# A change to a kernel

A Trainium2 kernel in raw Bass. Each change is traced through the code before it is run; then its result is given, and at the end why.

## The inputs

From the reference program:

~~~python
kernel_name = 'mk_macaron_d2_jaxref_r8_692c98'
~~~

The reference program's inputs, by name, type and shape:

~~~text
L0_attn_x: float32 [4, 1024, 128]
L0_attn_Wi: float32 [128, 128]
L0_attn_bi: float32 [128]
L0_attn_Wh: float32 [128, 128]
L0_attn_bh: float32 [128]
L0_ffn_w_up: float32 [512, 128]
L0_ffn_w_down: float32 [128, 512]
L1_attn_guidance_trajectories: float32 [64, 128]
L1_ffn_attn_mask: bool [512, 512]
L1_ffn_Wg: float32 [128, 16]
L1_ffn_Wq: float32 [16, 128, 64]
L1_ffn_bq: float32 [16, 64]
L1_ffn_Wkv: float32 [16, 128, 128]
L1_ffn_bkv: float32 [16, 128]
L1_ffn_Wo: float32 [16, 64, 128]
L1_ffn_bo: float32 [128]
L1_ffn_ln_g: float32 [128]
L1_ffn_ln_b: float32 [128]
~~~

## The kernel

This version passes the check below. Parts that the changes do not touch are left out, as marked.

~~~python
import math
from contextlib import ExitStack
import concourse.bass as bass
from concourse import mybir
fp32 = mybir.dt.float32
fp16 = mybir.dt.float16
bf16 = mybir.dt.bfloat16
ALU = mybir.AluOpType
ACT = mybir.ActivationFunctionType
P = 128
BATCH = 4
TIME = 1024
D = 128
FF = 512
BLOCKS = FF // P
STEPS = P // BATCH
TILES = TIME * BATCH // P
GUIDES = 64
WINDOW = 8
LN_EPS = 1e-5
RMS_EPS = 1e-8
MAG_EPS = 1e-6
WSUM_EPS = 1e-8
GUIDE = 0.4
HALF_MAX = 65504.0
LO = 2048.0
def build(nc, x, wup_t, wdown_t, wi_t, wh_t, b_i, b_h, guides, ln_g, ln_b, ident32, ident16, diag_mask,
          window_mats, window_eps, out):
    ctx = ExitStack()
    with ctx:
        def sb(name, shape, dt=fp32):
            return ctx.enter_context(nc.sbuf_tensor(name, shape, dt))
        def bank(name, dt=fp32):
            return ctx.enter_context(nc.psum_tensor(name, [P, 512], dt))
        def sem(name):
            return ctx.enter_context(nc.semaphore(name))
        X = sb("X", [P, TILES * D])
        up_w = sb("up_w", [P, FF], fp16)
        down_w = sb("down_w", [P, BLOCKS * D], fp16)
        wh_parts = sb("wh_parts", [P, 3, P], bf16)
        wh_low = sb("wh_low", [P, P], fp16)
        wi_parts = sb("wi_parts", [P, 3, P], bf16)
        bias = sb("bias", [1, P])
        bias_rows = sb("bias_rows", [P, P], bf16)
        ones16 = sb("ones16", [P, P], bf16)
        ones32 = sb("ones32", [P, P])
        id32 = sb("id32", [P, P])
        id16 = sb("id16", [P, P], fp16)
# ... lines 49 to 59 left out
        w32 = sb("w32", [P, 2, FF])
        wtmp = sb("wtmp", [P, 2, FF])
        wsign = sb("wsign", [P, 2, FF])
        absum = sb("absum", [P, 2])
        warm = sb("warm", [P, 1])
        thr = sb("thr", [P, 2])
# ... lines 66 to 68 left out
        rbias1 = sb("rbias1", [1, 2, P])
# ... lines 70 to 77 left out
        guess = [sb(f"guess{i}", [P, P], fp16) for i in range(2)]
        h_lo = [sb(f"h_lo{i}", [P, P], fp16) for i in range(2)]
        h_near = [sb(f"h_near{i}", [P, P], fp16) for i in range(2)]
        xi16 = sb("xi16", [P, P], fp16)
        F = {}
# ... lines 83 to 93 left out
        xn = sb("xn", [P, D])
        xn_hi, xn_lo = sb("xn_hi", [P, P], fp16), sb("xn_lo", [P, P], fp16)
# ... lines 96 to 125 left out
        Z = [bank("Z0"), bank("Z1")]
        HF = bank("HF")
        U = [bank("U0"), bank("U1")]
        ZP = bank("ZP")
        DN = bank("DN")
        TA = bank("TA")
        T, A, T_pre = TA[:, 0:P], TA[:, 2 * P:2 * P + D + 1], DN[:, 0:P]
        S = {}
# ... lines 134 to 148 left out
        z_ready, h_ready, hlo_ready = S["z"], S["h"], S["hlo"]
        near_ready, zp_ready, guess_ready = S["near"], S["zp"], S["guess"]
        block = ctx.enter_context(nc.Block())
        def after(eng, name, n):
            if isinstance(n, int) and n <= 0:
                return
            eng.wait_ge(S[name], n)
        def tile_of(t):
            return X[:, bass.ds(t * D, D)]
        def stages(r, only=None):
            if only:
                return tuple(only == s for s in ("pre", "first", "traj", "last"))
            if isinstance(r, int):
                return (r + 1 < TILES, 0 <= r - 1 < TILES, 0 <= r - 2 < TILES, 0 <= r - 3 < TILES)
            return True, True, True, True
        def after_recurrence():
            third_last_end = {1: 1, 3: 6.1, 4: 9.1, 5: 9.15, 6: 9.2, 7: 9.3, 8: 44.6, 9: 44.7, 10: 44.8}
            second_last = {0: 1.1, 2: 2.05, 3: 2.1, 4: 3.1, 5: 6.05, 7: 1.2, 8: 7.5, 12: 8.5, 13: 8.6, 14: 12.5, 15: 18.5,
                           16: 18.6, 17: 18.7, 18: 25.1, 19: 25.2, 20: 31, 22: 34.2, 24: 36.1, 26: 36.2, 27: 40.5,
                           28: 41.3, 29: 43.5, 30: 44.5, 31: 55.2}
            second_last_end = {0: 41.45, 1: 55.5, 3: 57.1, 4: 59.2, 5: 61.6, 6: 59.35, 7: 59.5, 8: 59.6, 9: 68.5,
                               10: 68.6}
            final = {13: 41.1, 14: 41.2, 16: 43, 15: 43.6, 17: 46, 18: 55.1, 19: 41.4, 21: 49.5, 31: 59.1}
            final_end = {1: 59.25, 2: 59.3}
            placed = [(k, TILES, "first", k) for k in range(STEPS)]
            for k in range(STEPS):
                placed.append((third_last_end.get(k, k), TILES, "last", k))
                placed.append((second_last.get(k, k), TILES, "traj", k))
                placed.append((second_last_end.get(k, 60 + k), TILES + 1, "last", k))
                placed.append((final.get(k, k + (31 if k <= 10 else 29)), TILES + 1, "traj", k))
                placed.append((final_end.get(k, 60 + k), TILES + 2, "last", k))
            rank = {(TILES, "first"): 0, (TILES, "last"): 1, (TILES, "traj"): 2, (TILES + 1, "last"): 3,
                    (TILES + 1, "traj"): 4, (TILES + 2, "last"): 5}
            return [(r, stage, k) for _, r, stage, k in sorted(placed, key=lambda e: (e[0], rank[e[1], e[2]]))]
        def mixed(r):
            return DN[:, 0:P] if r == TILES else x2[1 - r % 2][:]
        def post_T(r):
            return ZP[:, 0:P] if isinstance(r, int) and r == TILES else T
        def down_bank(s, n):
            if s == "pre":
                return DN
            return Z[1] if isinstance(n, int) and n == TILES else U[0]
        def gram_bank(s, n):
            if s == "pre":
                return Z[1] if n == 1 else DN
            return DN if n == TILES else down_bank(s, n)
        def step_of(r):
            if isinstance(r, int) and r >= TILES:
                return (Z[0] if r == TILES else U[1])[:, 0:P]
            return diff[:]
        def is_last(r):
            return isinstance(r, int) and r == TILES + 1
        def scores(r, width, stage):
            if is_last(r):
                return (HF if stage == 1 else Z[1])[:, 0:width]
            return A[:, 0:width]
        def unit_bank(r):
            return DN[:, 0:P] if r == TILES + 1 else T
        def pre_count(r):
            return min(r + 2, TILES) if isinstance(r, int) else r + 2
# ... lines 209 to 247 left out
            def iteration(r, par):
                for k in range(STEPS):
                    moves(r, par, k)
# ... lines 251 to 256 left out
        def _(pool):
# ... lines 258 to 288 left out
            def g_low(s, n, half):
                f = F[s]
                after(pool, s + f"g{half}", n)
                b = slice(2 * half, 2 * half + 2)
                nc.gpsimd.tensor_tensor(
                    f["g_parts"][:, b, 1, :], f["g"][:, half * 256:half * 256 + 256].rearrange("p (b c) -> p b c", b=2),
                    f["g_parts"][:, b, 0, :], ALU.subtract).then_inc(S[s + f"glo{half}"], 1)
            def root(dst, src, exponent, need, made, n):
                after(pool, need, n)
                nc.gpsimd.tensor_tensor(dst, src, exponent, ALU.pow).then_inc(S[made], 1)
            def fill(r, par, k, only=None):
                pre, first, traj, last = stages(r, only)
                n_pre, n_a, n_b, n_c = r + 2, r, r - 1, r - 2
                if r < 0 and k == 23:
                    root(F["pre"]["sd"][:], F["pre"]["mv"][:, :, 1], p_half[:], "premv", "presd", 4)
                if r == 0 and k == 3:
                    root(F["pre"]["sd"][:], F["pre"]["mv"][:, :, 1], p_half[:], "premv", "presd", 6)
                if r >= 0 and k == 21 and r + 3 < TILES:
                    root(F["pre"]["sd"][:], F["pre"]["mv"][:, :, 1], p_half[:], "premv", "presd", 2 * r + 8)
# ... lines 308 to 364 left out
            def iteration(r, par):
                for k in range(STEPS):
                    fill(r, par, k)
# ... lines 368 to 372 left out
        def _(act):
            def step(r, par, k):
                cols = slice(BATCH * k, BATCH * k + BATCH)
                if not (r == 0 and k == 0):
                    act.wait_ge(z_ready, r * STEPS + k)
                nc.scalar.activation(HF[:, cols], Z[par][:, cols], ACT.Tanh).then_inc(h_ready, 1)
                nc.scalar.activation(h_near[par][:, cols], Z[par][:, cols], ACT.Tanh).then_inc(near_ready, 1)
            def foresee(r, par, k):
                cols = slice(BATCH * k, BATCH * k + BATCH)
                first = r == 0 and k == 0
                if first:
                    act.wait_ge(S["xi16"], 1)
                else:
                    act.wait_ge(zp_ready, r * STEPS + (k + 1))
                nc.scalar.activation(guess[par][:, cols], (Z[par] if first else ZP)[:, cols],
                                     ACT.Tanh).then_inc(guess_ready, 1)
            def high(dst, src, need, made, n, scale=1.0):
                after(act, need, n)
                nc.scalar.activation(dst, src, ACT.Copy, scale=scale).then_inc(S[made], 1)
            def gelu_high(s, n, half, told):
                after(act, s + f"up{half}", n)
                done = nc.scalar.activation(F[s]["g_parts"][:, 2 * half:2 * half + 2, 0, :],
                                            U[half][:, 0:256].rearrange("p (b c) -> p b c", b=2), ACT.Gelu)
                if told:
                    done.then_inc(S[s + "ghi"], 1)
            def gelu_full(s, n, half):
                nc.scalar.activation(F[s]["g"][:, half * 256:half * 256 + 256], U[half][:, 0:256],
                                     ACT.Gelu).then_inc(S[s + f"g{half}"], 1)
            def fill(r, par, k, only=None):
                pre, first, traj, last = stages(r, only)
                n_pre, n_a, n_b, n_c = r + 2, r, r - 1, r - 2
                if k == 0 and r == -1:
                    act.wait_ge(S["in_up"], 16)
                    nc.scalar.activation(wtmp[:, 0, :], w32[:, 0, :], ACT.Abs,
                                         accum_out=absum[:, 0:1]).then_inc(S["abs"], 1)
                    nc.scalar.activation(wsign[:, 0, :], w32[:, 0, :], ACT.Sign).then_inc(S["sign"], 1)
                    act.wait_ge(S["in_down"], 16)
                    nc.scalar.activation(wtmp[:, 1, :], w32[:, 1, :], ACT.Abs,
                                         accum_out=absum[:, 1:2]).then_inc(S["abs_down"], 1)
                if k == 3 and pre:
                    high(F["pre"]["a_hi"][:], T_pre, "prexsT", "prea_hi", n_pre)
                if k == 3 and r == -1:
                    nc.scalar.activation(wsign[:, 1, :], w32[:, 1, :], ACT.Sign).then_inc(S["sign"], 1)
                if k == 7 and pre:
                    gelu_high("pre", n_pre, 0, r == -1)
                if k == 8 and first:
# ... lines 419 to 424 left out
                    gelu_high("pre", n_pre, 1, r == -1)
                if k == 11 and pre:
                    gelu_full("pre", n_pre, 1)
                if k == 12 and traj:
                    after(act, "diff", n_b)
                    nc.scalar.activation(sq_junk[:], step_of(r), ACT.Square, accum_out=mag2[:]).then_inc(S["mag2"], 1)
                if k == 14 and traj and is_last(r):
# ... lines 432 to 447 left out
                if k == 20 and traj and is_last(r):
                    after(act, "dots", n_b)
                    after(act, "imag", n_b)
                    nc.scalar.activation(th[:, 0:GUIDES], HF[:, 0:GUIDES], ACT.Tanh, scale=imag[:]).then_inc(S["th"], 1)
                if k == 20 and traj and not is_last(r):
                    after(act, "dots", n_b)
                    nc.scalar.activation(th[:], scores(r, P, 1), ACT.Tanh).then_inc(S["th"], 1)
                if k == 25 and pre:
                    high(xn_hi[:], T, "xnT", "xnhi", n_pre)
                if k == 27 and traj and is_last(r):
                    high(ex32[:], ZP[0:GUIDES, 0:P], "exT", "exhi", 1)
                if k == 27 and traj and not is_last(r):
# ... lines 460 to 462 left out
            def turn(r, par, k):
                fill(r, par, k)
                n, side = (r, par) if k + 1 < STEPS else (r + 1, 1 - par)
                if 0 <= n < TILES:
                    foresee(n, side, (k + 1) % STEPS)
                    step(n, side, (k + 1) % STEPS)
# ... lines 469 to 476 left out
        def _(dve):
            def step(r, par, k):
                cols = slice(BATCH * k, BATCH * k + BATCH)
                dve.wait_ge(h_ready, r * STEPS + (k + 1))
                nc.vector.tensor_tensor(h_lo[par][:, cols], HF[:, cols], guess[par][:, cols],
                                        ALU.subtract).then_inc(hlo_ready, 1)
            def stats(bn, src, made):
                nc.vector.bn_stats(bn[:, 0:6], src).then_inc(S[made], 1)
            def aggr(dst, src, need, made, n):
                after(dve, need, n)
                nc.vector.bn_aggr(dst, src).then_inc(S[made], 1)
            def aggr_pair(f, made, part, n):
                after(dve, made[:-2] + "bn", n)
                nc.vector.bn_aggr(f["mv"][:, part, :], f["bn"][:, 0:9 if part else 6]).then_inc(S[made], 1)
            def normalise(dst, src, mean, scale, need, made, n):
                after(dve, need, n)
                nc.vector.tensor_scalar(dst, src, mean, scale, ALU.subtract, ALU.mult).then_inc(S[made], 1)
            def gained(dst, src, mv, need, made, n):
                after(dve, need, n)
                nc.vector.scalar_tensor_tensor(dst, src, mv[:, 0:1], half_g[:], ALU.subtract,
                                               ALU.mult).then_inc(S[made], 1)
            def low(dst, src, hi, need, made, n):
                after(dve, need, n)
                nc.vector.tensor_tensor(dst, src, hi, ALU.subtract).then_inc(S[made], 1)
            def window_den(total, e_col):
                nc.vector.tensor_tensor(wden[:], total, weps[:, e_col:e_col + 1], ALU.max).then_inc(S["wden"], 1)
            def window_rec(n):
                after(dve, "wden", n)
                nc.vector.reciprocal(wrec[:], wden[:]).then_inc(S["wrec"], 1)
            def window_scale(n):
                after(dve, "wrec", n)
                nc.vector.tensor_tensor(wscale[:], wrec[:], gscale[:], ALU.mult).then_inc(S["wscale"], 1)
            def ffn_den(s, n):
                f = F[s]
                after(dve, s + "sd", n)
                nc.vector.scalar_tensor_tensor(f["den"][:], f["sd"][:, 1:2], RMS_EPS, f["sd"][:, 0:1],
                                               ALU.mult, ALU.add).then_inc(S[s + "den"], 1)
            def ffn_scale(s, n):
                f = F[s]
                after(dve, s + "den", n)
                nc.vector.reciprocal(f["scale"][:], f["den"][:]).then_inc(S[s + "scale"], 1)
            def g_low(s, n, half):
                f = F[s]
                after(dve, s + f"g{half}", n)
                b = slice(2 * half, 2 * half + 2)
                nc.vector.tensor_tensor(
                    f["g_parts"][:, b, 1, :], f["g"][:, half * 256:half * 256 + 256].rearrange("p (b c) -> p b c", b=2),
                    f["g_parts"][:, b, 0, :], ALU.subtract).then_inc(S[s + f"glo{half}"], 1)
            def sum_squares(s, n):
                f = F[s]
                after(dve, s + "gram", n)
                nc.vector.scalar_tensor_tensor(f["junk"][:], gram_bank(s, n)[:, P:3 * P], 1.0, dmask[:], ALU.mult, ALU.mult,
                                               accum_out=f["ss"][:]).then_inc(S[s + "ss"], 1)
            def out_den(s, n):
                f = F[s]
                after(dve, s + "rms", n)
                nc.vector.tensor_scalar(f["rden"][:], f["rms"][:], 2.0 / math.sqrt(FF), 2.0 * RMS_EPS,
                                        ALU.mult, ALU.add).then_inc(S[s + "rden"], 1)
            def out_scale(s, n):
                f = F[s]
                after(dve, s + "rden", n)
                nc.vector.reciprocal(f["rs"][:], f["rden"][:]).then_inc(S[s + "rs"], 1)
            def ffn_out(s, n, dst, res):
                f = F[s]
                after(dve, s + "rs", n)
                if s == "pre" and n == 1 or s == "post" and n == TILES:
                    dve.wait_ge(S["down"], 1 if s == "pre" else 2)
                nc.vector.scalar_tensor_tensor(dst, down_bank(s, n)[:, 0:P], f["rs"][:], res, ALU.mult,
                                               ALU.add).then_inc(S[s + "y"], 1)
            def fill(r, par, k, only=None):
# ... lines 547 to 551 left out
                if r < 0:
# ... lines 553 to 561 left out
                        normalise(fp["xs"][:], tile_of(0), fp["mv"][:, 0, 0:1], fp["scale"][:], "prescale", "prexs", 1)
                    if k == 6:
                        low(fp["a_lo"][:], T_pre, fp["a_hi"][:], "prea_hi", "prea_lo", 1)
                    if k == 9:
                        thresholds(1)
                        down_weights(0)
                        g_low("pre", 1, 0)
                    if k == 10:
                        g_low("pre", 1, 1)
                        down_weights(1)
                    if k == 18:
                        split_high()
                        split_rest(0)
                    if k == 21:
                        dve.wait_ge(S["in_x1"], 16)
                        stats(fp["bn"], tile_of(1), "prebn")
                        split_rest(1)
                    if k == 22:
                        aggr_pair(fp, "premv", 0, 2)
                        split_rest(2)
                        aggr_pair(fp, "premv", 1, 2)
                    if k == 25:
                        ffn_den("pre", 2)
                        ffn_scale("pre", 2)
                    if k == 27:
                        normalise(fp["xs"][:], tile_of(1), fp["mv"][:, 0, 0:1], fp["scale"][:], "prescale", "prexs", 2)
                if r == 0:
                    if k == 1:
                        stats(fp["bn"], tile_of(2), "prebn")
                    if k == 2:
                        aggr_pair(fp, "premv", 0, 3)
                        aggr_pair(fp, "premv", 1, 3)
                if r == TILES - 1:
# ... lines 595 to 709 left out
                        ffn_out("pre", n_pre, x1[1 - par][:], tile_of(r + 1))
# ... lines 711 to 728 left out
                if k == 25 and here:
                    sum_squares("post", n_a)
                if k == 26:
                    if pre:
                        low(xn_lo[:], T, xn_hi[:], "xnhi", "xnlo", n_pre)
                    if traj and is_last(r):
                        g = slice(0, GUIDES)
                        after(dve, "rec0", n_b)
# ... lines 737 to 756 left out
                if k == 28:
                    if here and r == TILES:
                        after(dve, "x2", r)
                    if here:
                        ffn_out("post", n_a, x3[:], x2[pa][:])
                    if pre:
                        after(dve, "xi", n_pre)
                        nc.vector.tensor_scalar(xi16[:], Z[1 - par][:, 0:P], HALF_MAX, -HALF_MAX, ALU.min,
                                                ALU.max).then_inc(S["xi16"], 1)
                if k == (28 if r == TILES else 29) and traj and not is_last(r):
                    after(dve, "infl", n_b)
                    nc.vector.reciprocal(rsum[:], scores(r, D + 1, 1)[:, D:D + 1]).then_inc(S["rsum"], 1)
# ... lines 769 to 794 left out
                    window_rec(n_c)
                if k == 2 and last and r == TILES + 2:
                    window_scale(n_c)
            def residual(p, n):
                after(dve, "n1t", n)
                after(dve, "n1r", n)
                nc.vector.scalar_tensor_tensor(x4[p][:], N1["t"][:], N1["r"][:], N1["xb"][:], ALU.mult,
                                               ALU.add).then_inc(S["x4"], 1)
            def second_last_first(r, par, k):
                if k == 23:
# ... lines 805 to 819 left out
            def turn(r, par, k):
                if r == -1:
                    first_tile(k)
                prepare_guides(r, k)
                fill(r, par, k)
                n, side = (r, par) if k + 1 < STEPS else (r + 1, 1 - par)
                if 0 <= n < TILES:
                    step(n, side, (k + 1) % STEPS)
            def thresholds(i):
                dve.wait_ge(S["thr_sum"], i + 1)
                nc.vector.tensor_scalar(thr[:, i:i + 1], (A, HF)[i][:, 0:1], 0.5 / (FF * D), None,
                                        ALU.mult).then_inc(S["thr"], 1)
            def up_weights():
                dve.wait_ge(S["sign"], 1)
                dve.wait_ge(S["thr"], 1)
                for c in (slice(0, FF // 2), slice(FF // 2, FF)):
                    nc.vector.scalar_tensor_tensor(up_w[:, c], wtmp[:, 0, c], thr[:, 0:1], wsign[:, 0, c], ALU.is_gt,
                                                   ALU.mult).then_inc(S["tern"], 1)
            def down_weights(half):
                dve.wait_ge(S["sign"], 2)
                dve.wait_ge(S["thr"], 2)
                c = slice(half * FF // 2, half * FF // 2 + FF // 2)
                nc.vector.scalar_tensor_tensor(down_w[:, c], wtmp[:, 1, c], thr[:, 1:2], wsign[:, 1, c], ALU.is_gt,
                                               ALU.mult).then_inc(S["tern"], 1)
            def split_high():
                dve.wait_ge(S["in_b1"], 32)
                nc.vector.tensor_tensor(bias[:], rbias1[0:1, 0, :], rbias1[0:1, 1, :], ALU.add).then_inc(S["tern"], 1)
                dve.wait_ge(S["in_r"], 32)
                nc.vector.tensor_scalar(wh_low[:], rw32[:, 1, :], HALF_MAX, -HALF_MAX, ALU.min,
                                        ALU.max).then_inc(S["tern"], 1)
                for i, w in enumerate((wi_parts, wh_parts)):
                    nc.vector.tensor_copy(w[:, 0, :], rw32[:, i, :]).then_inc(S["split"], 1)
            def split_rest(part):
                for i, w in enumerate((wi_parts, wh_parts)):
                    dve.wait_ge(S["split"], 2 * part + 1 + i)
                    if part == 0:
                        nc.vector.tensor_tensor(rtmp[:, i, :], rw32[:, i, :], w[:, 0, :],
                                                ALU.subtract).then_inc(S["split"], 1)
                    if part == 1:
                        nc.vector.tensor_copy(w[:, 1, :], rtmp[:, i, :]).then_inc(S["split"], 1)
                    if part == 2:
                        nc.vector.tensor_tensor(w[:, 2, :], rtmp[:, i, :], w[:, 1, :],
                                                ALU.subtract).then_inc(S["tern"], 1)
            def first_tile(k):
                if k == 0:
                    dve.wait_ge(S["in_x0"], 16)
                if k == 5:
                    thresholds(0)
                    up_weights()
                if k == 16:
                    dve.wait_ge(S["in_mask"], 16)
            def prepare_guides(r, k):
# ... lines 872 to 942 left out
        def _(pe):
            def mm(dst, stationary, moving, start, stop):
                return nc.tensor.matmul(dst, stationary, moving, start=start, stop=stop, skip_group_check=True)
            def loaded(dst, stationary, moving, start, stop):
                return nc.tensor.add_instruction(mybir.InstMatmult(
                    name=nc.get_next_instruction_name(), start_tensor_calc=start, stop_tensor_calc=stop,
                    ldweights=False, bass_skip_group_check=True, tile_size=(P, P), tile_position=(0, 0),
                    engine=nc.tensor.engine, ins=[nc.tensor.lower_ap(moving), nc.tensor.lower_ap(stationary)],
                    outs=[nc.tensor.lower_ap(dst)]))
            def before(par, k):
                end = BATCH * k if k else P
                return par if k else 1 - par, slice(end - BATCH, end)
            def input_copy(r, k):
                if r == 0:
                    pe.wait_ge(S["xi16"], 1)
                else:
                    pe.wait_ge(guess_ready, r * STEPS)
                return mm(ZP[:, 0:P], id16[:], xi16[:], True, False)
            def ahead_step(r, par, k):
                cols = slice(BATCH * k, BATCH * k + BATCH)
                side, last = before(par, k)
                nc.tensor.ldweights(wh_low[:])
                pe.wait_ge(near_ready, r * STEPS + k)
                loaded(ZP[:, cols], wh_low[:], h_near[side][:, last], False, True).then_inc(zp_ready, 1)
                for part in (2, 1, 0):
                    mm(Z[par][:, cols], wh_parts[:, part, :], guess[side][:, last], False, False)
            def low_step(r, par, k):
                cols = slice(BATCH * k, BATCH * k + BATCH)
                side, last = before(par, k)
                if k == 11 and r >= 1:
                    after(pe, "preg0", min(r + 2, TILES))
                nc.tensor.ldweights(wh_low[:])
                pe.wait_ge(hlo_ready, r * STEPS + k)
                loaded(Z[par][:, cols], wh_low[:], h_lo[side][:, last], False, True).then_inc(z_ready, 1)
            def up(s, n, i):
                half, part, second = i // 4, i // 2 % 2, i % 2
                b = 2 * half + second
                if s == "post" and i == 4:
                    after(pe, "preg1", min(n + 2, TILES))
                if i in (0, 2):
                    after(pe, s + ("a_lo" if part else "a_hi"), n)
                a = F[s]["a_lo" if part else "a_hi"]
                last = mm(U[half][:, second * P:second * P + P], up_w[:, b * P:b * P + P], a[:],
                          i % 4 == 0, part == 1)
                if i in (3, 7):
                    last.then_inc(S[s + f"up{half}"], 1)
            def down(s, n, i):
                b, part = i // 2, i % 2
                if i in (0, 4):
                    after(pe, s + f"glo{i // 4}", n)
                mm(down_bank(s, n)[:, 0:P], F[s]["g_parts"][:, b, part, :], down_w[:, b * D:b * D + D], i == 0, i == 7)
            def gram(s, b, opens=True):
                g = F[s]["g_parts"]
                last = mm(down_bank(s, 0)[:, P:3 * P], g[:, b, 0, :], g[:, b, :, :].rearrange("p a c -> p (a c)"),
                          opens and b == 0, b == BLOCKS - 1)
                if b == BLOCKS - 1:
                    last.then_inc(S[s + "gram"], 1)
            def down_and_gram(s, n):
                g, d, q = F[s]["g_parts"], down_bank(s, n), gram_bank(s, n)
                def products(half, part, which):
                    for b in (2 * half, 2 * half + 1):
                        if which == "down":
                            done = mm(d[:, 0:P], g[:, b, part, :], down_w[:, b * D:b * D + D], b + part == 0, False)
                        else:
                            done = mm(q[:, (1 + part) * P:(2 + part) * P], g[:, b, 0, :], g[:, b, part, :],
                                      b + part == 0, False)
                    return done
# ... lines 1010 to 1015 left out
                after(pe, s + "ghi", 2)
                products(1, 0, "gram")
                if s == "pre":
                    pe.wait_ge(S["tern"], 3)
                    products(0, 0, "down")
                after(pe, s + "glo0", n)
                products(0, 1, "gram")
# ... lines 1023 to 1026 left out
                after(pe, s + "glo1", n)
                products(1, 1, "gram").then_inc(S[s + "gram"], 1)
                if s == "pre":
                    pe.wait_ge(S["tern"], 4)
                    products(1, 0, "down")
                else:
                    products(0, 1, "down")
                products(1, 1, "down").then_inc(S["down"], 1)
            def transpose(src, need, n, made, dst):
                after(pe, need, n)
                nc.tensor.transpose(dst, src, id32[:]).then_inc(S[made], 1)
            def biases(par):
                mm(Z[1 - par][:, 0:P], bias_rows[:], ones16[:], True, False)
            def first_biases(i):
                mm(Z[i][:, 0:P], bias[:], ones32[0:1, :], True, False)
            def input_product(n, par, i):
                if i in (0, 3):
                    after(pe, "xnlo" if i else "xnhi", n)
                w, a = [(wi_parts[:, 2, :], xn_hi[:]), (wi_parts[:, 1, :], xn_hi[:]), (wi_parts[:, 0, :], xn_hi[:]),
                        (wi_parts[:, 1, :], xn_lo[:]), (wi_parts[:, 0, :], xn_lo[:])][i]
                last = mm(Z[1 - par][:, 0:P], w, a, False, False)
                if i == 4:
                    last.then_inc(S["xi"], 1)
            def fill(r, par, k, only=None):
                pre, first, traj, last = stages(r, only)
# ... lines 1052 to 1153 left out
                    gram("post", 2 * halves.index(k), r < TILES - 1)
                    gram("post", 2 * halves.index(k) + 1)
                if r == -1 and k == 19:
                    pe.wait_ge(S["tern"], 5)
                    pe.wait_ge(S["press"], 1)
                    first_biases(0)
                    first_biases(1)
                if k == 24 and pre:
                    if r in (0, 1):
                        pe.wait_ge(S["gprep"], 18 if r else 6)
                    transpose(xn[:], "xn", r + 2, "xnT", T)
                if k == 26 and pre:
                    if r == -1:
                        pe.wait_ge(S["tern"], 8)
                    for i in range(4):
                        input_product(r + 2, par, i)
                if k == 27 and pre:
                    input_product(r + 2, par, 4)
                if k == 26 and traj and is_last(r):
                    after(pe, "ex", r - 1)
                    nc.tensor.transpose(ZP[0:GUIDES, 0:P], ex[:, 0:GUIDES], id32[:]).then_inc(S["exT"], 1)
                if k == 28 and traj and is_last(r):
                    after(pe, "exhi", r - 1)
                    mm(scores(r, D, 1), ex32[:], gval[:], True, True).then_inc(S["infl"], 1)
                    after(pe, "glo", 1)
                    gates = (gate_hi[:], gate_lo[:], v_hi[1 - par][:, D:D + 1], v_lo[1 - par][:, D:D + 1])
# ... lines 1180 to 1182 left out
                if k == 28 and traj and not is_last(r):
                    after(pe, "exlo", r - 1)
                    infl = scores(r, D + 1, 1)
                    mm(infl, ex_hi[:], guide_val[:, 0, :], True, False)
                    mm(infl, ex_hi[:], guide_val[:, 1, :], False, False)
                    mm(infl, ex_lo[:], guide_val[:, 0, :], False, True).then_inc(S["infl"], 1)
                if r == -1 and k in (1, 3):
                    i = k // 3
                    pe.wait_ge(S["abs_down" if i else "abs"], 1)
                    mm((A, HF)[i][:, 0:1], ones32[:], absum[:, i:i + 1], True, True).then_inc(S["thr_sum"], 1)
                if r == 0 and k == 9:
                    pe.wait_ge(S["gprep"], 3)
                    nc.tensor.transpose(A[0:1, 0:GUIDES], gsm[:, 1:2], id32[0:GUIDES, 0:GUIDES]).then_inc(S["gpe"], 1)
                if r == 0 and k == 16:
                    pe.wait_ge(S["gprep"], 5)
# ... lines 1198 to 1224 left out
    for to in range(STEPS):
# ... lines 1226 to 1243 left out
def kernel(**inputs):
# ... lines 1245 to 1269 left out
    args = [nc.dram_tensor(n, a.shape, mybir.dt.from_np(a.dtype), kind="ExternalInput").ap() for n, a in arrays.items()]
    out = nc.dram_tensor("result", (TIME * BATCH, D), fp32, kind="ExternalOutput").ap()
# ... lines 1272 to 1276 left out
~~~

## The check

Each version is built for the chip and then run in the instruction-level simulator with its race detector on. The run must end, and the outputs must be finite and agree with the reference within bounds. A version can fail by a data race, a semaphore race, a deadlock, NaN or inf, wrong values, a read of memory that it has not written, or a refusal by the build. The simulator fills memory that was never written with NaN and refuses most reads of bytes that still belong to an earlier tile.

## Change 1, to the kernel above

~~~diff
--- before.py
+++ after.py
@@ -16,6 +16,8 @@
 STEPS = P // BATCH
 TILES = TIME * BATCH // P
 GUIDES = 64
+SOON = 8
+FIRST = SOON * BATCH
 WINDOW = 8
 LN_EPS = 1e-5
 RMS_EPS = 1e-8
@@ -162,13 +164,13 @@
                 return (r + 1 < TILES, 0 <= r - 1 < TILES, 0 <= r - 2 < TILES, 0 <= r - 3 < TILES)
             return True, True, True, True
         def after_recurrence():
-            third_last_end = {1: 1, 3: 6.1, 4: 9.1, 5: 9.15, 6: 9.2, 7: 9.3, 8: 44.6, 9: 44.7, 10: 44.8}
+            third_last_end = {1: 1, 3: 6.1, 4: 9.1, 5: 9.15, 6: 9.2, 7: 9.3, 8: 40.4, 9: 41.15, 10: 41.2}
             second_last = {0: 1.1, 2: 2.05, 3: 2.1, 4: 3.1, 5: 6.05, 7: 1.2, 8: 7.5, 12: 8.5, 13: 8.6, 14: 12.5, 15: 18.5,
                            16: 18.6, 17: 18.7, 18: 25.1, 19: 25.2, 20: 31, 22: 34.2, 24: 36.1, 26: 36.2, 27: 40.5,
                            28: 41.3, 29: 43.5, 30: 44.5, 31: 55.2}
             second_last_end = {0: 41.45, 1: 55.5, 3: 57.1, 4: 59.2, 5: 61.6, 6: 59.35, 7: 59.5, 8: 59.6, 9: 68.5,
                                10: 68.6}
-            final = {13: 41.1, 14: 41.2, 16: 43, 15: 43.6, 17: 46, 18: 55.1, 19: 41.4, 21: 49.5, 31: 59.1}
+            final = {13: 41.1, 14: 41.2, 16: 43, 15: 43.45, 17: 55.05, 18: 55.1, 19: 41.4, 21: 49.5, 31: 59.1}
             final_end = {1: 59.25, 2: 59.3}
             placed = [(k, TILES, "first", k) for k in range(STEPS)]
             for k in range(STEPS):
@@ -188,6 +190,10 @@
             if s == "pre":
                 return DN
             return Z[1] if isinstance(n, int) and n == TILES else U[0]
+        def sums(r, par, k):
+            if r == 0 and k < SOON:
+                return Z[1][:, P + BATCH * k:P + BATCH * k + BATCH]
+            return Z[par][:, BATCH * k:BATCH * k + BATCH]
         def gram_bank(s, n):
             if s == "pre":
                 return Z[1] if n == 1 else DN
@@ -299,9 +305,9 @@
             def fill(r, par, k, only=None):
                 pre, first, traj, last = stages(r, only)
                 n_pre, n_a, n_b, n_c = r + 2, r, r - 1, r - 2
-                if r < 0 and k == 23:
+                if r < 0 and k == 27:
                     root(F["pre"]["sd"][:], F["pre"]["mv"][:, :, 1], p_half[:], "premv", "presd", 4)
-                if r == 0 and k == 3:
+                if r == 0 and k == 6:
                     root(F["pre"]["sd"][:], F["pre"]["mv"][:, :, 1], p_half[:], "premv", "presd", 6)
                 if r >= 0 and k == 21 and r + 3 < TILES:
                     root(F["pre"]["sd"][:], F["pre"]["mv"][:, :, 1], p_half[:], "premv", "presd", 2 * r + 8)
@@ -375,8 +381,8 @@
                 cols = slice(BATCH * k, BATCH * k + BATCH)
                 if not (r == 0 and k == 0):
                     act.wait_ge(z_ready, r * STEPS + k)
-                nc.scalar.activation(HF[:, cols], Z[par][:, cols], ACT.Tanh).then_inc(h_ready, 1)
-                nc.scalar.activation(h_near[par][:, cols], Z[par][:, cols], ACT.Tanh).then_inc(near_ready, 1)
+                nc.scalar.activation(HF[:, cols], sums(r, par, k), ACT.Tanh).then_inc(h_ready, 1)
+                nc.scalar.activation(h_near[par][:, cols], sums(r, par, k), ACT.Tanh).then_inc(near_ready, 1)
             def foresee(r, par, k):
                 cols = slice(BATCH * k, BATCH * k + BATCH)
                 first = r == 0 and k == 0
@@ -384,7 +390,7 @@
                     act.wait_ge(S["xi16"], 1)
                 else:
                     act.wait_ge(zp_ready, r * STEPS + (k + 1))
-                nc.scalar.activation(guess[par][:, cols], (Z[par] if first else ZP)[:, cols],
+                nc.scalar.activation(guess[par][:, cols], sums(r, par, k) if first else ZP[:, cols],
                                      ACT.Tanh).then_inc(guess_ready, 1)
             def high(dst, src, need, made, n, scale=1.0):
                 after(act, need, n)
@@ -406,13 +412,12 @@
                     nc.scalar.activation(wtmp[:, 0, :], w32[:, 0, :], ACT.Abs,
                                          accum_out=absum[:, 0:1]).then_inc(S["abs"], 1)
                     nc.scalar.activation(wsign[:, 0, :], w32[:, 0, :], ACT.Sign).then_inc(S["sign"], 1)
+                if k == 3 and pre:
+                    high(F["pre"]["a_hi"][:], T_pre, "prexsT", "prea_hi", n_pre)
+                if k == 3 and r == -1:
                     act.wait_ge(S["in_down"], 16)
                     nc.scalar.activation(wtmp[:, 1, :], w32[:, 1, :], ACT.Abs,
                                          accum_out=absum[:, 1:2]).then_inc(S["abs_down"], 1)
-                if k == 3 and pre:
-                    high(F["pre"]["a_hi"][:], T_pre, "prexsT", "prea_hi", n_pre)
-                if k == 3 and r == -1:
-                    nc.scalar.activation(wsign[:, 1, :], w32[:, 1, :], ACT.Sign).then_inc(S["sign"], 1)
                 if k == 7 and pre:
                     gelu_high("pre", n_pre, 0, r == -1)
                 if k == 8 and first:
@@ -425,6 +430,8 @@
                     gelu_high("pre", n_pre, 1, r == -1)
                 if k == 11 and pre:
                     gelu_full("pre", n_pre, 1)
+                if k == 11 and r == -1:
+                    nc.scalar.activation(wsign[:, 1, :], w32[:, 1, :], ACT.Sign).then_inc(S["sign"], 1)
                 if k == 12 and traj:
                     after(act, "diff", n_b)
                     nc.scalar.activation(sq_junk[:], step_of(r), ACT.Square, accum_out=mag2[:]).then_inc(S["mag2"], 1)
@@ -452,8 +459,12 @@
                 if k == 20 and traj and not is_last(r):
                     after(act, "dots", n_b)
                     nc.scalar.activation(th[:], scores(r, P, 1), ACT.Tanh).then_inc(S["th"], 1)
-                if k == 25 and pre:
-                    high(xn_hi[:], T, "xnT", "xnhi", n_pre)
+                if k == 25 and pre and r < 0:
+                    high(xn_hi[:, 0:FIRST], T[:, 0:FIRST], "xnT", "xnhi", 1)
+                if k == 0 and r == 0:
+                    high(xn_hi[:, FIRST:P], U[0][:, FIRST:P], "xnT", "xnhi", 2)
+                if k == 25 and pre and r >= 0:
+                    high(xn_hi[:], T, "xnT", "xnhi", n_pre + 1)
                 if k == 27 and traj and is_last(r):
                     high(ex32[:], ZP[0:GUIDES, 0:P], "exT", "exhi", 1)
                 if k == 27 and traj and not is_last(r):
@@ -562,33 +573,41 @@
                         normalise(fp["xs"][:], tile_of(0), fp["mv"][:, 0, 0:1], fp["scale"][:], "prescale", "prexs", 1)
                     if k == 6:
                         low(fp["a_lo"][:], T_pre, fp["a_hi"][:], "prea_hi", "prea_lo", 1)
+                        up_weights(1)
+                    if k == 7:
+                        split_high()
                     if k == 9:
-                        thresholds(1)
-                        down_weights(0)
                         g_low("pre", 1, 0)
                     if k == 10:
                         g_low("pre", 1, 1)
+                        thresholds(1)
+                        down_weights(0)
+                    if k == 18:
                         down_weights(1)
-                    if k == 18:
-                        split_high()
+                        sum_biases()
+                    if k == 22:
                         split_rest(0)
-                    if k == 21:
+                    if k == 24:
+                        split_rest(1)
+                        split_rest(2)
+                    if k == 27:
                         dve.wait_ge(S["in_x1"], 16)
                         stats(fp["bn"], tile_of(1), "prebn")
-                        split_rest(1)
-                    if k == 22:
                         aggr_pair(fp, "premv", 0, 2)
-                        split_rest(2)
                         aggr_pair(fp, "premv", 1, 2)
-                    if k == 25:
+                if r == 0:
+                    if k == 0:
                         ffn_den("pre", 2)
                         ffn_scale("pre", 2)
-                    if k == 27:
+                    if k == 1:
+                        low(xn_lo[:, FIRST:P], U[0][:, FIRST:P], xn_hi[:, FIRST:P], "xnhi", "xnlo", 2)
+                    if k == 2:
                         normalise(fp["xs"][:], tile_of(1), fp["mv"][:, 0, 0:1], fp["scale"][:], "prescale", "prexs", 2)
-                if r == 0:
-                    if k == 1:
+                    if k == 3:
+                        clamped(xi16[:, FIRST:P], Z[0][:, FIRST:P], 2)
+                    if k == 4:
                         stats(fp["bn"], tile_of(2), "prebn")
-                    if k == 2:
+                    if k == 5:
                         aggr_pair(fp, "premv", 0, 3)
                         aggr_pair(fp, "premv", 1, 3)
                 if r == TILES - 1:
@@ -729,8 +748,10 @@
                 if k == 25 and here:
                     sum_squares("post", n_a)
                 if k == 26:
-                    if pre:
-                        low(xn_lo[:], T, xn_hi[:], "xnhi", "xnlo", n_pre)
+                    if pre and r < 0:
+                        low(xn_lo[:, 0:FIRST], T[:, 0:FIRST], xn_hi[:, 0:FIRST], "xnhi", "xnlo", 1)
+                    if pre and r >= 0:
+                        low(xn_lo[:], T, xn_hi[:], "xnhi", "xnlo", n_pre + 1)
                     if traj and is_last(r):
                         g = slice(0, GUIDES)
                         after(dve, "rec0", n_b)
@@ -759,10 +780,10 @@
                         after(dve, "x2", r)
                     if here:
                         ffn_out("post", n_a, x3[:], x2[pa][:])
-                    if pre:
-                        after(dve, "xi", n_pre)
-                        nc.vector.tensor_scalar(xi16[:], Z[1 - par][:, 0:P], HALF_MAX, -HALF_MAX, ALU.min,
-                                                ALU.max).then_inc(S["xi16"], 1)
+                    if pre and r < 0:
+                        clamped(xi16[:, 0:FIRST], Z[1][:, P:P + FIRST], 1)
+                    if pre and r >= 0:
+                        clamped(xi16[:], Z[1 - par][:, 0:P], n_pre + 1)
                 if k == (28 if r == TILES else 29) and traj and not is_last(r):
                     after(dve, "infl", n_b)
                     nc.vector.reciprocal(rsum[:], scores(r, D + 1, 1)[:, D:D + 1]).then_inc(S["rsum"], 1)
@@ -795,6 +816,9 @@
                     window_rec(n_c)
                 if k == 2 and last and r == TILES + 2:
                     window_scale(n_c)
+            def clamped(dst, src, n):
+                after(dve, "xi", n)
+                nc.vector.tensor_scalar(dst, src, HALF_MAX, -HALF_MAX, ALU.min, ALU.max).then_inc(S["xi16"], 1)
             def residual(p, n):
                 after(dve, "n1t", n)
                 after(dve, "n1r", n)
@@ -829,12 +853,12 @@
                 dve.wait_ge(S["thr_sum"], i + 1)
                 nc.vector.tensor_scalar(thr[:, i:i + 1], (A, HF)[i][:, 0:1], 0.5 / (FF * D), None,
                                         ALU.mult).then_inc(S["thr"], 1)
-            def up_weights():
+            def up_weights(half):
                 dve.wait_ge(S["sign"], 1)
                 dve.wait_ge(S["thr"], 1)
-                for c in (slice(0, FF // 2), slice(FF // 2, FF)):
-                    nc.vector.scalar_tensor_tensor(up_w[:, c], wtmp[:, 0, c], thr[:, 0:1], wsign[:, 0, c], ALU.is_gt,
-                                                   ALU.mult).then_inc(S["tern"], 1)
+                c = slice(half * FF // 2, half * FF // 2 + FF // 2)
+                nc.vector.scalar_tensor_tensor(up_w[:, c], wtmp[:, 0, c], thr[:, 0:1], wsign[:, 0, c], ALU.is_gt,
+                                               ALU.mult).then_inc(S["tern"], 1)
             def down_weights(half):
                 dve.wait_ge(S["sign"], 2)
                 dve.wait_ge(S["thr"], 2)
@@ -842,13 +866,14 @@
                 nc.vector.scalar_tensor_tensor(down_w[:, c], wtmp[:, 1, c], thr[:, 1:2], wsign[:, 1, c], ALU.is_gt,
                                                ALU.mult).then_inc(S["tern"], 1)
             def split_high():
-                dve.wait_ge(S["in_b1"], 32)
-                nc.vector.tensor_tensor(bias[:], rbias1[0:1, 0, :], rbias1[0:1, 1, :], ALU.add).then_inc(S["tern"], 1)
                 dve.wait_ge(S["in_r"], 32)
                 nc.vector.tensor_scalar(wh_low[:], rw32[:, 1, :], HALF_MAX, -HALF_MAX, ALU.min,
                                         ALU.max).then_inc(S["tern"], 1)
                 for i, w in enumerate((wi_parts, wh_parts)):
                     nc.vector.tensor_copy(w[:, 0, :], rw32[:, i, :]).then_inc(S["split"], 1)
+            def sum_biases():
+                dve.wait_ge(S["in_b1"], 32)
+                nc.vector.tensor_tensor(bias[:], rbias1[0:1, 0, :], rbias1[0:1, 1, :], ALU.add).then_inc(S["tern"], 1)
             def split_rest(part):
                 for i, w in enumerate((wi_parts, wh_parts)):
                     dve.wait_ge(S["split"], 2 * part + 1 + i)
@@ -865,7 +890,7 @@
                     dve.wait_ge(S["in_x0"], 16)
                 if k == 5:
                     thresholds(0)
-                    up_weights()
+                    up_weights(0)
                 if k == 16:
                     dve.wait_ge(S["in_mask"], 16)
             def prepare_guides(r, k):
@@ -955,17 +980,21 @@
             def input_copy(r, k):
                 if r == 0:
                     pe.wait_ge(S["xi16"], 1)
-                else:
-                    pe.wait_ge(guess_ready, r * STEPS)
+                    return mm(ZP[:, 0:FIRST], id16[:], xi16[:, 0:FIRST], True, False)
+                pe.wait_ge(guess_ready, r * STEPS)
                 return mm(ZP[:, 0:P], id16[:], xi16[:], True, False)
             def ahead_step(r, par, k):
                 cols = slice(BATCH * k, BATCH * k + BATCH)
                 side, last = before(par, k)
+                if r == 0 and k == SOON - 2:
+                    pe.wait_ge(S["xi16"], 2)
+                    pe.wait_ge(near_ready, k)
+                    mm(ZP[:, FIRST:P], id16[:], xi16[:, FIRST:P], False, False)
                 nc.tensor.ldweights(wh_low[:])
                 pe.wait_ge(near_ready, r * STEPS + k)
                 loaded(ZP[:, cols], wh_low[:], h_near[side][:, last], False, True).then_inc(zp_ready, 1)
                 for part in (2, 1, 0):
-                    mm(Z[par][:, cols], wh_parts[:, part, :], guess[side][:, last], False, False)
+                    mm(sums(r, par, k), wh_parts[:, part, :], guess[side][:, last], False, False)
             def low_step(r, par, k):
                 cols = slice(BATCH * k, BATCH * k + BATCH)
                 side, last = before(par, k)
@@ -973,7 +1002,7 @@
                     after(pe, "preg0", min(r + 2, TILES))
                 nc.tensor.ldweights(wh_low[:])
                 pe.wait_ge(hlo_ready, r * STEPS + k)
-                loaded(Z[par][:, cols], wh_low[:], h_lo[side][:, last], False, True).then_inc(z_ready, 1)
+                loaded(sums(r, par, k), wh_low[:], h_lo[side][:, last], False, True).then_inc(z_ready, 1)
             def up(s, n, i):
                 half, part, second = i // 4, i // 2 % 2, i % 2
                 b = 2 * half + second
@@ -1039,12 +1068,14 @@
                 mm(Z[1 - par][:, 0:P], bias_rows[:], ones16[:], True, False)
             def first_biases(i):
                 mm(Z[i][:, 0:P], bias[:], ones32[0:1, :], True, False)
-            def input_product(n, par, i):
+                if i == 1:
+                    mm(Z[i][:, P:P + FIRST], bias[:], ones32[0:1, 0:FIRST], False, False)
+            def input_product(n, dst, cols, i):
                 if i in (0, 3):
                     after(pe, "xnlo" if i else "xnhi", n)
-                w, a = [(wi_parts[:, 2, :], xn_hi[:]), (wi_parts[:, 1, :], xn_hi[:]), (wi_parts[:, 0, :], xn_hi[:]),
-                        (wi_parts[:, 1, :], xn_lo[:]), (wi_parts[:, 0, :], xn_lo[:])][i]
-                last = mm(Z[1 - par][:, 0:P], w, a, False, False)
+                w, a = [(wi_parts[:, 2, :], xn_hi), (wi_parts[:, 1, :], xn_hi), (wi_parts[:, 0, :], xn_hi),
+                        (wi_parts[:, 1, :], xn_lo), (wi_parts[:, 0, :], xn_lo)][i]
+                last = mm(dst, w, a[:, cols], False, False)
                 if i == 4:
                     last.then_inc(S["xi"], 1)
             def fill(r, par, k, only=None):
@@ -1154,21 +1185,32 @@
                     gram("post", 2 * halves.index(k), r < TILES - 1)
                     gram("post", 2 * halves.index(k) + 1)
                 if r == -1 and k == 19:
-                    pe.wait_ge(S["tern"], 5)
+                    pe.wait_ge(S["tern"], 6)
                     pe.wait_ge(S["press"], 1)
                     first_biases(0)
                     first_biases(1)
                 if k == 24 and pre:
                     if r in (0, 1):
                         pe.wait_ge(S["gprep"], 18 if r else 6)
-                    transpose(xn[:], "xn", r + 2, "xnT", T)
+                    if r == -1:
+                        after(pe, "xn", 1)
+                        nc.tensor.transpose(T[:, 0:FIRST], xn[0:FIRST, :], id32[0:FIRST, 0:FIRST]).then_inc(S["xnT"], 1)
+                        nc.tensor.transpose(U[0][:, 0:P], xn[:], id32[:]).then_inc(S["xnT"], 1)
+                    else:
+                        transpose(xn[:], "xn", r + 2, "xnT", T)
                 if k == 26 and pre:
                     if r == -1:
                         pe.wait_ge(S["tern"], 8)
-                    for i in range(4):
-                        input_product(r + 2, par, i)
-                if k == 27 and pre:
-                    input_product(r + 2, par, 4)
+                        for i in range(5):
+                            input_product(1, Z[1][:, P:P + FIRST], slice(0, FIRST), i)
+                    else:
+                        for i in range(4):
+                            input_product(r + 3, Z[1 - par][:, 0:P], slice(0, P), i)
+                if k == 27 and pre and r >= 0:
+                    input_product(r + 3, Z[1 - par][:, 0:P], slice(0, P), 4)
+                if k == 1 and r == 0:
+                    for i in range(5):
+                        input_product(2, Z[0][:, FIRST:P], slice(FIRST, P), i)
                 if k == 26 and traj and is_last(r):
                     after(pe, "ex", r - 1)
                     nc.tensor.transpose(ZP[0:GUIDES, 0:P], ex[:, 0:GUIDES], id32[:]).then_inc(S["exT"], 1)
@@ -1186,8 +1228,8 @@
                     mm(infl, ex_hi[:], guide_val[:, 0, :], True, False)
                     mm(infl, ex_hi[:], guide_val[:, 1, :], False, False)
                     mm(infl, ex_lo[:], guide_val[:, 0, :], False, True).then_inc(S["infl"], 1)
-                if r == -1 and k in (1, 3):
-                    i = k // 3
+                if r == -1 and k in (1, 7):
+                    i = k // 7
                     pe.wait_ge(S["abs_down" if i else "abs"], 1)
                     mm((A, HF)[i][:, 0:1], ones32[:], absum[:, i:i + 1], True, True).then_inc(S["thr_sum"], 1)
                 if r == 0 and k == 9:
~~~

### Trace

1. Hunks in order.
 - Constants `SOON = 8`, `FIRST = 32`.
 - `after_recurrence`: new ranks for some late pieces.
 - `sums`: tile 0, steps 0 to 7 accumulate in `Z[1][:, 128:160]`.
 - Pool: `root` at r=-1 moves to k=27, and at r=0 to k=6.
 - ACT: `step` and `foresee` read `sums`. The down `Abs` moves to k=3 and the second `Sign` to k=11. `xn_hi` is made in two parts for tile 0.
 - DVE fill: `up_weights(1)` k=6, `split_high` k=7, `thresholds(1)` and `down_weights(0)` k=10, `down_weights(1)` and `sum_biases` k=18, `split_rest` k=22 and 24, tile 1 statistics k=27, the rest in r=0.
 - DVE helpers: `clamped`, `up_weights(half)`, `split_high` without the bias, `sum_biases`.
 - PE: split `input_copy`, an extra product in `ahead_step` at k=6, `first_biases` with 32 more columns, `input_product` with a destination, `tern` 6 before the biases, two transposes into `T` and `U[0]`, tile-0 products in two groups, `thr_sum` at k=7.

2. Tile-0 counts. `xnT`: the two transposes at r=-1 give 1 and 2, and r=0 k=24 gives 3. ACT waits 1, 2, then `n_pre + 1` = 3. `xnhi` and `xnlo` follow 1, 2, 3, and PE waits 1, 2, then `r + 3` = 3. `xi` gives 1 at r=-1, 2 at r=0 k=1, 3 at r=0 k=27, and `clamped` waits 1, 2, 3. At r=1 each is 4 on both sides, and the same offset carries on. These agree.

3. Do the new columns in `Z[1]` lose a partial sum? `first_biases(1)` opens with start=True on columns 0 to 127, which clears the written bits of the whole bank. The product on 128 to 159 with start=False then finds clear bits and overwrites. The Trainium skill's PSUM page states that clearing covers the 2 KiB bank and that a product without the flag overwrites where the bit is clear. Later products there add. ZP uses the same form: `ZP[:, 0:FIRST]` with start=True, then columns 32 to 127 with start=False. Column 32 is first needed at step 8, and the extra product comes at step 6. Its bank is read by ACT `foresee`. The line `pe.wait_ge(near_ready, k)` orders it after the earlier guesses, since `foresee` precedes `step` on the ACT queue. This closes on the printed lines.

4. Who reads `xn_hi[:, 32:128]` early? The tile-0 first group takes `a[:, 0:32]` only, matching the part ACT wrote. The second group waits `xnhi` 2 and `xnlo` 2. `Z[0][:, 32:128]` already holds the bias by `first_biases(0)`. `xi16[:, 32:128]` is read after `xi16` 2. The transposes have legal shapes: `xn[0:32, :]` gives 128 by 32 with a 32 by 32 identity.

5. `U[0]` at r=-1 k=24 takes a 128-column transpose. Earlier use of `U[0]` is by the pre up products, whose readers are GELUs at k=7 to 11, before the `xn` that PE waits for. The use of `U[0]` in r=0 by later fills lies in lines left out, so nothing is claimed there.

6. `tern` is one shared counter, and its order has been changed. Before the change the DVE order was up half 0 (1), up half 1 (2), down half 0 (3), down half 1 (4), bias (5), `wh_low` (6), then `wi_parts` and `wh_parts` low (7, 8). After it: `up_weights(0)` k=5 → 1; `up_weights(1)` k=6 → 2; `split_high` k=7 writes `wh_low` → 3; `down_weights(0)` k=10 → 4; `down_weights(1)` k=18 → 5; `sum_biases` k=18 → 6; `split_rest(2)` k=24 → 7 and 8. The bias wait was moved to 6 accordingly, and 8 still means everything.

7. Were the waits for the down weights moved too? `down_and_gram` is outside the diff and still holds, for "pre", `pe.wait_ge(S["tern"], 3)` ahead of `products(0, 0, "down")`, and `pe.wait_ge(S["tern"], 4)` ahead of `products(1, 0, "down")`. Value 3 is now met by `wh_low`, and value 4 by `down_weights(0)`. So the first pair of products reads `down_w[:, 0:256]` without waiting for its writer, and the second reads `down_w[:, 256:512]` without waiting for `down_weights(1)`.

8. Does another wait order them? Before the first down products PE waits `s + "ghi"` 2, an ACT increment from the two `gelu_high` calls, before k=11. `down_weights(0)` waits `sign` 2, which ACT issues at k=11 after `gelu_full`. So even ACT's own order puts the needed `Sign` after the GELU that frees PE. The later `glo0` and `glo1` come from DVE `g_low` at k=9 and k=10, both ahead of `down_weights(0)` in the queue. For half 1, `glo1` likewise precedes `down_weights(1)` by eight turns. Lines 1010 to 1015 and 1023 to 1026 are left out, but nothing printed covers the writes.

9. In the other direction, does DVE wait for PE before writing? `thresholds(1)` waits `thr_sum` 2, raised by the product at PE k=7. That does not order the PE read of `down_w` with the write at k=10. The sum of squares waits `pregram`, and `down_weights(0)` itself carries only `sign` and `thr`. So the accesses of half 0 have no edge either way.

10. What would be read: on the likely timing PE reaches `products(0, 0, "down")` before `down_w` is written at all, so the bytes are also unwritten. An unwritten read or a NaN is a companion symptom of the same missing order.

11. Remaining: `thr_sum` writes `HF[:, 0:1]` at PE k=7, before the first `step` writes HF. `split_rest` waits on `split` 1 to 6 still match the order of increments. The moved `root` waits `premv` 4 and 6, met by the statistics at r=-1 k=27 and r=0 k=5.

12. Forecast: the stale `tern` thresholds leave PE reads of `down_w` unordered with the DVE writes on every schedule. The most likely first report is the data race, with a read of unwritten bytes and NaN behind it.

Verdict before the run: it fails with a data race (chance of passing: 4 in 100).

### Result

The version read memory that it had not written, or went out of bounds.

~~~text
RuntimeError: Attempt to read data for sbuf tensor down_w (id: 8) accessed memory that's uninitialized
~~~

## Trying a fix

Step 7 found it: the uninitialized `down_w` (id 8) in the message is read through the stale `tern` 3, and `tern` 4 is stale likewise. The repair must supply counts 4 and 5, raised by `down_weights(0)` and `down_weights(1)`; the new DVE order stays.

~~~diff
--- before.py
+++ after.py
@@ -1046,5 +1046,5 @@
                 products(1, 0, "gram")
                 if s == "pre":
-                    pe.wait_ge(S["tern"], 3)
+                    pe.wait_ge(S["tern"], 4)
                     products(0, 0, "down")
                 after(pe, s + "glo0", n)
@@ -1057,5 +1057,5 @@
                 products(1, 1, "gram").then_inc(S[s + "gram"], 1)
                 if s == "pre":
-                    pe.wait_ge(S["tern"], 4)
+                    pe.wait_ge(S["tern"], 5)
                     products(1, 0, "down")
                 else:
~~~

Each pair of down products now waits for the DVE write of its own half. The new risk is a deadlock: `down_weights(1)` sits at k=18, so nothing earlier on the DVE queue may wait for `down`. The `pregram` increment precedes the wait for 5, so the sum of squares is safe, and `ffn_out` likely comes later. Left-out uses of `Z[1]` and `U[0]` could still hide a second fault, though the printed counts agree. Chance of passing: 86 in 100.

The patched version passed the check.

The run confirms the waits for 4 and 5 together; neither hunk was tested alone, and the patched version was not run on a chip. The patch cures the fault: each wait now counts through the writer of its own half. It keeps the new DVE order. The place of `ffn_out` rested on left-out lines, which the forecast marked only by "likely"; the pass shows no deadlock there. The message names `down_w` but no column, so that the read went through the wait for 3, and not through the one for 4, is inferred from the order of the queues.

## Why change 1 failed

A wait for a count names no writer, so reordering the increments of a shared counter can change what an old value means. The rule comes from the code. Before the change, values 3 and 4 protected these products because the third and fourth increments were the two `down_weights` halves, in that order. A run on a chip could go wrong too: the Trainium skill's architecture page says that engines run in parallel and synchronise only through semaphores.

The trace in hindsight. Steps 6 to 8 found the cause; the forecast kind of failure was wrong. Step 10 had the deciding fact, "the bytes are also unwritten", and called it "a companion symptom". Step 12 then ranked a data race first without asking which check speaks first when the read precedes the only write.

The message shows that the read reached bytes not yet written, and the stated check refuses such a read. The missing order is certain, but the order of the reports, with the unwritten read "behind it", was assumed.

The second half's fault in step 7 follows from the same count, and the patched version mends it with the wait for 5, though no run tested that wait alone. Step 5 is loose in one harmless point: the GELUs at k=10 and k=11, `gelu_high("pre", n_pre, 1, r == -1)` and `gelu_full("pre", n_pre, 1)`, read `U[1]`, not `U[0]`.

To carry over. When a change adds, removes or reorders increments of a shared counting semaphore, recount every wait on it, including waits in functions the diff leaves alone. If the freed reader likely runs before the first write of a buffer, forecast, under this check, an unwritten read ahead of a data race.
